# A change to a kernel

A Trainium2 kernel in Tile for eight cores. Each change is traced through the code before it is run; then its result is given, and at the end why.

## The inputs

From the reference program:

~~~python
kernel_name = 'mk_decoder_postln_d1_seqx_r8_bb0b5a'
~~~

The reference program's inputs, by name, type and shape, before any split over the cores:

~~~text
x: bfloat16 [16, 128, 128]
ctx_1024: bfloat16 [16, 128, 128]
L0_attn_Wq: bfloat16 [128, 128]
L0_attn_bq: bfloat16 [128]
L0_attn_Wk: bfloat16 [128, 128]
L0_attn_bk: bfloat16 [128]
L0_attn_Wv: bfloat16 [128, 128]
L0_attn_bv: bfloat16 [128]
L0_attn_Wo: bfloat16 [128, 128]
L0_attn_bo: bfloat16 [128]
L0_attn_Weq: bfloat16 [128, 128]
L0_attn_beq: bfloat16 [128]
L0_attn_Wek: bfloat16 [128, 128]
L0_attn_bek: bfloat16 [128]
L0_attn_amp_w: bfloat16 [16, 128]
L0_attn_amp_b: bfloat16 [16]
L0_attn_ph_w: bfloat16 [16, 128]
L0_attn_ph_b: bfloat16 [16]
L0_attn_mix_w: bfloat16 [16, 8, 8]
L0_attn_mix_b: bfloat16 [16, 8]
L0_attn_ln_g: bfloat16 [128]
L0_attn_ln_b: bfloat16 [128]
L0_xattn_Wq: bfloat16 [128, 128]
L0_xattn_bq: bfloat16 [128]
L0_xattn_Wk: bfloat16 [128, 128]
L0_xattn_bk: bfloat16 [128]
L0_xattn_Wv: bfloat16 [128, 128]
L0_xattn_bv: bfloat16 [128]
L0_xattn_Wo: bfloat16 [128, 128]
L0_xattn_bo: bfloat16 [128]
L0_ffn_gate_w: bfloat16 [16, 128]
L0_ffn_w1: bfloat16 [16, 128, 64]
L0_ffn_w3: bfloat16 [16, 128, 64]
L0_ffn_w2: bfloat16 [16, 64, 128]
~~~

## The kernel

This version passes the check below.

~~~python
from contextlib import ExitStack
import ml_dtypes
import numpy as np
from concourse import mybir
from concourse.libnrt import PhysicalAddress, get_dma_mask_from_physical, logical_to_physical_core_id
BF = mybir.dt.bfloat16
FH = mybir.dt.float16
F32 = mybir.dt.float32
ALU = mybir.AluOpType
AF = mybir.ActivationFunctionType
ET = mybir.EngineType
P = 128
H = 16
HD = 8
ISC = float(1.0 / np.sqrt(8.0))
RT = float(np.sqrt(128.0))
def input_shard_spec():
    s = (("core_a", "core_b", "hbm"), None, None)
    return {"x": s, "ctx_1024": s}
def _tables():
    p = np.arange(P)
    mask4 = ((p[:, None] % 32) // 8 == np.arange(4)[None, :]).astype(np.float32)
    blk = ((p[:, None] // 8) == np.arange(H)[None, :]).astype(np.float32)
    sel = np.zeros((P, 8, P), np.float32)
    for a in range(8):
        for q in range(P):
            sel[2 * a + q // 64, a, q] = 1.0
    pos = 2 * (p % 64) + p // 64
    dec = 0.5 * np.exp(-0.1 * np.abs(pos[:, None] - pos[None, :]).astype(np.float32))
    bf = ml_dtypes.bfloat16
    return np.concatenate([mask4, blk], axis=1).astype(bf), sel.reshape(P, 1024).astype(bf), dec.astype(np.float32)
def _eps_cols():
    e = 128e-5
    a = np.float16(np.sqrt(e))
    if float(a) ** 2 > e:
        a = np.nextafter(a, np.float16(0))
    b = np.float16(np.sqrt(e - float(a) ** 2))
    return float(a), float(b)
def kernel(tc, ins, outs):
    nc = tc.nc
    out = outs[0]
    V, S, G, T = nc.vector, nc.scalar, nc.gpsimd, nc.tensor
    tb_np, sel_np, dec_np = _tables()
    tb_d = nc.inline_tensor(tb_np, name="c_tb")
    sel_d = nc.inline_tensor(sel_np, name="c_sel")
    dec_d = nc.inline_tensor(dec_np, name="c_dec")
    with (
        tc.sbuf_pool(name="const", bufs=1) as cp,
        tc.sbuf_pool(name="work", bufs=1) as wp,
        tc.sbuf_pool(name="exps", bufs=8) as ep,
        tc.psum_pool(name="sc", bufs=4) as scp,
        tc.psum_pool(name="mm", bufs=4) as mp,
        tc.manual_schedule(),
        ExitStack() as stack,
    ):
        def row(ap):
            return ap.rearrange("(o p) -> o p", o=1)
        def col(ap):
            return ap.rearrange("(p o) -> p o", o=1)
        A = lambda k: ins["L0_attn_" + k]
        X = lambda k: ins["L0_xattn_" + k]
        def load(eng, name, shape, src, dt=BF):
            t = cp.tile(shape, dt, name=name)
            eng.dma_start(out=t[:], in_=src)
            return t
        S.preload_act_table_set("silu_and_others")
        br = cp.tile([P, 672], BF, name="br")
        V.memset(br[:], 0.0)
        ones = cp.tile([P, 256], BF, name="ones")
        V.memset(ones[:], 1.0)
        qb = br[:, 0:512].rearrange("p (i q) -> p i q", i=4)
        apb = br[:, 512:544]
        xvrow = br[:, 544:672]
        sp, gp = nc.sync, nc.gpsimd
        x_sb = load(sp, "x_sb", [P, 2, P], ins["x"][:, :, :].rearrange("b t d -> t b d"))
        ident = cp.tile([P, P], BF, name="ident")
        G.memset(ident[:], 1.0)
        G.affine_select(out=ident[:], in_=ident[:], pattern=[[-1, P]], compare_op=ALU.is_equal, fill=0.0, base=0, channel_multiplier=1)
        Wek = load(sp, "Wek", [P, P], A("Wek")[:, :])
        Weq = load(sp, "Weq", [P, P], A("Weq")[:, :])
        gp.dma_start(out=qb[0:1, 1, :], in_=row(A("bek")[:]))
        gp.dma_start(out=qb[0:1, 0, :], in_=row(A("beq")[:]))
        tb = load(gp, "tb", [P, 20], tb_d[:, :])
        gp.dma_start(out=qb[0:1, 2, :], in_=row(A("bq")[:]))
        Wk = load(sp, "Wk", [P, P], A("Wk")[:, :])
        Wq = load(sp, "Wq", [P, P], A("Wq")[:, :])
        apw = cp.tile([32, P], BF, name="apw")
        sp.dma_start(out=apw[0:16, :], in_=A("amp_w")[:, :])
        sp.dma_start(out=apw[16:32, :], in_=A("ph_w")[:, :])
        gp.dma_start(out=apb[0:1, 0:16], in_=row(A("amp_b")[:]))
        gp.dma_start(out=apb[0:1, 16:32], in_=row(A("ph_b")[:]))
        mixn = load(sp, "mixn", [P, HD], A("mix_w").rearrange("h o d -> (h o) d"))
        dec = load(sp, "dec", [P, P], dec_d[:, :], F32)
        Wv = load(sp, "Wv", [P, P], A("Wv")[:, :])
        rv = cp.tile([P, 384], BF, name="rv")
        bd = cp.tile([P, H, HD], BF, name="bd")
        G.tensor_tensor(bd[:], mixn[:].unsqueeze(1).to_broadcast([P, H, HD]), tb[:, 4:20].unsqueeze(2).to_broadcast([P, H, HD]), ALU.mult)
        G.tensor_copy(rv[:, 0:P], ident[:])
        bvc = load(gp, "bvc", [P, 1], col(A("bv")[:]))
        mbc = load(gp, "mbc", [P, 1], A("mix_b")[:, :].rearrange("h (d o) -> (h d) o", o=1))
        Wo = load(sp, "Wo", [P, P], A("Wo")[:, :])
        c_sb = load(sp, "c_sb", [P, 2, P], ins["ctx_1024"][:, :, :].rearrange("b t d -> t b d"))
        xWk = load(sp, "xWk", [P, P], X("Wk")[:, :])
        xWv = load(sp, "xWv", [P, P], X("Wv")[:, :])
        lnb = load(sp, "lnb", [P, P], row(A("ln_b")[:]).to_broadcast([P, P]))
        lng = load(sp, "lng", [P, P], row(A("ln_g")[:]).to_broadcast([P, P]))
        xWq = load(sp, "xWq", [P, P], X("Wq")[:, :])
        xWo = load(sp, "xWo", [P, P], X("Wo")[:, :])
        gw = load(sp, "gw", [16, P], ins["L0_ffn_gate_w"][:, :])
        boc = load(sp, "boc", [P, 1], col(A("bo")[:]))
        sp.dma_start(out=qb[0:1, 3, :], in_=row(X("bq")[:]))
        sp.dma_start(out=xvrow[0:1, :], in_=row(X("bv")[:]))
        xboc = load(sp, "xboc", [P, 1], col(X("bo")[:]))
        w2 = load(sp, "w2", [P, 8, P], ins["L0_ffn_w2"][:, :, :].rearrange("(a e) i o -> (e i) a o", e=2))
        sel = load(sp, "sel", [P, 8, P], sel_d[:, :].rearrange("e (a q) -> e a q", a=8))
        w1 = load(sp, "w1", [P, 16, 64], ins["L0_ffn_w1"][:, :, :].rearrange("e h i -> h e i"))
        w3 = load(sp, "w3", [P, 16, 64], ins["L0_ffn_w3"][:, :, :].rearrange("e h i -> h e i"))
        pid = cp.tile([P, P], BF, name="pid")
        V.tensor_copy(pid[:].rearrange("p (s t) -> p s t", s=2), ident[:].rearrange("p (t s) -> p s t", s=2))
        nhz = cp.tile([P, 2], F32, name="nhz")
        V.memset(nhz[:, 0:1], -0.5)
        V.memset(nhz[:, 1:2], 0.0)
        nhalf = nhz[:, 0:1]
        vaug = wp.tile([P, 2, H, 9], FH, name="vaug")
        V.memset(vaug[:, :, :, 8:9], 1.0)
        v2aug = wp.tile([P, 2, H, 9], FH, name="v2aug")
        V.memset(v2aug[:, :, :, 8:9], 1.0)
        ea, eb = _eps_cols()
        epsc = cp.tile([P, 2], FH, name="epsc")
        V.memset(epsc[:], 0.0)
        V.memset(epsc[0:1, 0:1], ea)
        V.memset(epsc[0:1, 1:2], eb)
        em = [wp.tile([P, P], BF, name=f"em{b}") for b in range(2)]
        for b in range(2):
            V.memset(em[b][:], 0.0)
        every = wp.tile([64, 2, 8, 256], BF, name="every")
        V.memset(every[:, 0], 0.0)
        S.copy(every[:, 1].rearrange("p r f -> p (r f)").bitcast(F32), nhz[0:64, 1:2].to_broadcast([64, 1024]))
        def tps(srcs, name="ps_t", dt=BF, idn=None):
            ps = mp.tile([P, len(srcs), P], dt, name=name, tag="mm")
            for i, s in enumerate(srcs):
                T.transpose(ps[:, i, : s.shape[0]], s, ident[: s.shape[0], : s.shape[0]])
            return ps
        def flat(t):
            return t.rearrange("p a b -> p (a b)")
        identh = cp.tile([P, P], FH, name="identh")
        V.tensor_copy(identh[:], ident[:])
        cen = cp.tile([P, P], BF, name="cen")
        V.tensor_scalar(cen[:], ident[:], -1.0 / P, None, ALU.add)
        cenh = cp.tile([P, P], FH, name="cenh")
        V.tensor_scalar(cenh[:], ident[:], -1.0 / P, None, ALU.add)
        xT = cp.tile([P, 2, P], BF, name="xT")
        xTf = flat(xT[:])
        psx = mp.tile([P, 2, P], F32, name="psx", tag="mm")
        for b in range(2):
            T.matmul(psx[:, b, :], lhsT=x_sb[:, b, :], rhs=pid[:], start=True, stop=True)
        V.tensor_copy(xT[:], psx[:])
        wA = cp.tile([P, 2, P], BF, name="wA")
        ps = tps([Wek[:], Weq[:]])
        S.copy(wA[:], ps[:])
        idc = cp.tile([P, 2, H, HD], BF, name="idc")
        idf = idc[:].rearrange("p a h d -> p (a h d)")
        i8 = ident[:].rearrange("p (h d) -> p h d", d=8)
        V.tensor_copy(idf[:, 0:P], ident[:])
        V.tensor_copy(idc[:, 1, :, 1:8], i8[:, :, 0:7])
        V.tensor_copy(idc[:, 1, :, 0:1], i8[:, :, 7:8])
        maskrep = cp.tile([P, 4, P], FH, name="maskrep")
        V.tensor_copy(maskrep[:], tb[:, 0:4].unsqueeze(2).to_broadcast([P, 4, P]))
        pek = scp.tile([P, 256], F32, name="pek", tag="sc")
        peq = scp.tile([P, 256], F32, name="peq", tag="sc")
        for i, t in ((0, peq), (1, pek)):
            T.matmul(t[:], lhsT=qb[:, i, :], rhs=ones[:], start=True, stop=False, skip_group_check=True)
        for i, t in ((1, peq), (0, pek)):
            T.matmul(t[:], lhsT=wA[:, i, :], rhs=xTf, start=False, stop=True, skip_group_check=True)
        ekT = wp.tile([P, 256], FH, name="ekT")
        eqT = wp.tile([P, 256], FH, name="eqT")
        qT = wp.tile([P, 256], FH, name="qT")
        kT = wp.tile([P, 256], FH, name="kT")
        eqm = [wp.tile([P, 4, P], FH, name=f"eqm{b}") for b in range(2)]
        qm = [wp.tile([P, 4, P], FH, name=f"qm{b}") for b in range(2)]
        q2m = [wp.tile([P, 4, P], FH, name=f"q2m{b}") for b in range(2)]
        def masked(eng, dst, src):
            eng.tensor_tensor(dst[:], src.unsqueeze(1).to_broadcast([P, 4, P]), maskrep[:], ALU.mult)
        S.copy(eqT[:], peq[:])
        wA2 = cp.tile([P, 2, P], BF, name="wA2")
        ps = tps([Wk[:], Wq[:]])
        S.copy(wA2[:], ps[:])
        S.copy(ekT[:], pek[:])
        masked(V, eqm[0], eqT[:, 0:P])
        ps = tps([apw[:]])
        apT = cp.tile([P, 32], BF, name="apT")
        S.copy(apT[:], ps[:, 0, 0:32])
        pq_ = mp.tile([P, 2, 256], F32, name="pq_", tag="mm")
        sct = {}
        ctxt = {}
        def hslice(j):
            return slice(32 * j, 32 * j + 32)
        def E(b, j):
            sc = scp.tile([P, 4, P], F32, name="sc", tag="sc")
            sct[b, j] = sc
            T.matmul(sc[:], lhsT=ekT[hslice(j), b * P : b * P + P], rhs=eqm[b][hslice(j)], start=True, stop=False, skip_group_check=True)
        def M(b, j):
            sc = sct[b, j]
            V.tensor_tensor(sc[:], sc[:], dec[:].unsqueeze(1).to_broadcast([P, 4, P]), ALU.mult)
        exs = {}
        def SM(b, j):
            sc = sct[b, j]
            T.matmul(sc[:], lhsT=kT[hslice(j), b * P : b * P + P], rhs=qm[b][hslice(j)], start=False, stop=True, skip_group_check=True)
        def EX(b, j):
            ex = ep.tile([P, 4, P], BF, name="ex")
            exs[b, j] = ex
            S.activation(ex[:], sct[b, j][:], AF.Exp, scale=ISC)
        def AVn(b):
            ctxt[b] = mp.tile([P, H, 9], F32, name="ctx", tag="mm")
        def AV(b, j, va):
            for h in range(4):
                T.matmul(ctxt[b][:, 4 * j + h, :], lhsT=exs[b, j][:, h, :], rhs=va[:, b, 4 * j + h, :], start=True, stop=True)
        def CS(b):
            for j in range(4):
                sc = scp.tile([P, 4, P], F32, name="sc", tag="sc")
                T.matmul(sc[:], lhsT=k2T[hslice(j), b * P : b * P + P], rhs=q2m[b][hslice(j)], start=True, stop=True, skip_group_check=True)
                sct[b, j] = sc
        def CX(b, j):
            ex = ep.tile([P, 4, P], BF, name="ex")
            exs[b, j] = ex
            S.activation(ex[:], sct[b, j][:], AF.Exp, scale=ISC)
        rall = wp.tile([P, 4, H], F32, name="rall")
        t12 = wp.tile([P, 2, 2, H, HD], F32, name="t12")
        D = {}
        def n1(b, slot, name):
            ctx = ctxt[b]
            r = rall[:, slot, :]
            V.reciprocal(r, ctx[:, :, 8:9].rearrange("p h o -> p (h o)"))
            cn = wp.tile([P, H, HD], FH, name="cn_" + name)
            V.tensor_tensor(cn[:], ctx[:, :, 0:8], r.unsqueeze(2).to_broadcast([P, H, HD]), ALU.mult)
            D["cn", name] = cn
        def nT(name):
            pt = mp.tile([P, P], FH, name="pt", tag="mm")
            T.transpose(pt[:], D["cn", name][:].rearrange("p h d -> p (h d)"), identh[:])
            D["pt", name] = pt
        def n2(name, eng=None):
            ct = wp.tile([P, P], FH, name="ct_" + name)
            (S.copy if eng is S else V.tensor_copy)(ct[:], D["pt", name][:])
            D["ct", name] = ct
        def opre(name, res_l, res_r, bc):
            po = mp.tile([P, 130], F32, name="po", tag="mm")
            T.matmul(po[:, 128:130], lhsT=ones[:, 0:P], rhs=epsc[:], start=True, stop=True, skip_group_check=True)
            T.matmul(po[:, 0:P], lhsT=res_l, rhs=res_r, start=True, stop=False, skip_group_check=True)
            T.matmul(po[:, 0:P], lhsT=bc[:].to_broadcast([P, P]), rhs=cen[:], start=False, stop=False, skip_group_check=True)
            D["po", name] = po
        def opr(name, wo):
            T.matmul(D["po", name][:, 0:P], lhsT=D["ct", name][:], rhs=wo, start=False, stop=True, skip_group_check=True)
        def rstd(name):
            po = D["po", name]
            junk = wp.tile([P, 130], BF, name="jk_" + name)
            ss = wp.tile([P, 1], F32, name="ss_" + name)
            S.activation(junk[:], po[:], AF.Square, accum_out=ss[:])
            rs = wp.tile([P, 1], F32, name="rs_" + name)
            G.tensor_tensor(rs[:], ss[:], nhalf, ALU.pow)
            D["rs", name] = rs
        x1T = wp.tile([P, 2, P], FH, name="x1T")
        x2T = wp.tile([P, 2, P], FH, name="x2T")
        res = wp.tile([P, 2, P], BF, name="res")
        def z1(b):
            z = wp.tile([P, P], F32, name=f"z{b}")
            V.tensor_tensor(z[:], D["po", f"s{b}"][:, 0:P], lngs[:], ALU.mult)
            D["z", b] = z
        def z2(b):
            z = D["z", b]
            V.scalar_tensor_tensor(z[:], z[:], D["rs", f"s{b}"][:], xb[:, b, :], ALU.mult, ALU.add)
        def z3(b):
            st = wp.tile([P, 6], F32, name=f"st{b}")
            V.bn_stats(st[:], D["z", b][:])
            D["st", b] = st
        def z4(b):
            mv = wp.tile([P, 2], F32, name=f"mv{b}")
            V.bn_aggr(mv[:], D["st", b][:])
            D["mv", b] = mv
        def z5(b):
            ve = wp.tile([P, 1], F32, name=f"ve{b}")
            V.tensor_scalar(ve[:], D["mv", b][:, 1:2], 1e-5, None, ALU.add)
            r2 = wp.tile([P, 1], F32, name=f"r2{b}")
            G.tensor_tensor(r2[:], ve[:], nhalf, ALU.pow)
            D["r2", b] = r2
        def x1n(b):
            x1 = wp.tile([P, P], FH, name=f"x1{b}")
            V.tensor_scalar(x1[:], D["z", b][:], D["mv", b][:, 0:1], D["r2", b][:], ALU.subtract, ALU.mult)
            pt = mp.tile([P, P], FH, name="pt", tag="mm")
            T.transpose(pt[:], x1[:], identh[:])
            D["pt", f"x1{b}"] = pt
        def x1t(b):
            V.tensor_copy(x1T[:, b, :], D["pt", f"x1{b}"][:])
            pq2 = mp.tile([P, P], F32, name="pq2", tag="mm")
            T.matmul(pq2[:], lhsT=qb[:, 3, :], rhs=ones[:, 0:P], start=True, stop=False)
            T.matmul(pq2[:], lhsT=xWqT[:], rhs=x1T[:, b, :], start=False, stop=True)
            D["pq2", b] = pq2
        def q2(b):
            masked(V, q2m[b], D["pq2", b][:])
        def x2n(b):
            x2 = wp.tile([P, P], FH, name=f"x2{b}")
            V.tensor_scalar(x2[:], D["po", f"c{b}"][:, 0:P], D["rs", f"c{b}"][:], RT, ALU.mult, ALU.mult)
            pt = mp.tile([P, P], FH, name="pt", tag="mm")
            T.transpose(pt[:], x2[:], identh[:])
            D["pt", f"x2{b}"] = pt
        def x2t(b):
            V.tensor_copy(x2T[:, b, :], D["pt", f"x2{b}"][:])
        def g1(b):
            pl = mp.tile([P, 16], F32, name="pl", tag="mm")
            T.matmul(pl[:], lhsT=x2T[:, b, :], rhs=gwT[:], start=True, stop=True)
            m8 = wp.tile([P, 8], F32, name=f"m8{b}")
            V.max(m8[:], pl[:])
            t = wp.tile([P, 16], F32, name=f"t{b}")
            S.activation(t[:], pl[:], AF.Tanh, scale=-1.0, bias=m8[:, 0:1])
            D["g", b] = (pl, m8, t)
        def g2(b):
            pl, m8, t = D["g", b]
            dn = wp.tile([P, 16], F32, name=f"dn{b}")
            V.tensor_scalar(dn[:], t[:], 1.0, None, ALU.add)
            V.reciprocal(dn[:], dn[:])
            V.scalar_tensor_tensor(dn[:], t[:], 1.0, dn[:], ALU.subtract, ALU.mult)
            ev = wp.tile([P, 16], F32, name=f"ev{b}")
            sm = wp.tile([P, 1], F32, name=f"sm{b}")
            V.scalar_tensor_tensor(ev[:], pl[:], m8[:, 3:4], dn[:], ALU.is_ge, ALU.mult, accum_out=sm[:])
            V.reciprocal(sm[:], sm[:])
            V.tensor_scalar(em[b][:, 0:16], ev[:], sm[:], None, ALU.mult)
        def g3(b):
            pt = mp.tile([P, P], BF, name="pt", tag="mm")
            T.transpose(pt[:], em[b][:], ident[:])
            scT = wp.tile([P, P], BF, name=f"scT{b}")
            V.tensor_copy(scT[:], pt[:])
            D["scT", b] = scT
        def gu(b, c):
            for n, w in (("g", w1), ("u", w3)):
                t = scp.tile([P, 4, P], F32, name=n, tag="sc")
                D[n, b, c] = t
                for k in range(4):
                    a = 4 * c + k
                    T.matmul(t[:, k, :], lhsT=w[:, 2 * a : 2 * a + 2, :].rearrange("p e i -> p (e i)"), rhs=x2T[:, b, :], start=True, stop=True)
        def silu(b, c):
            sg = wp.tile([P, 4, P], BF, name=f"sg{b}{c}")
            S.activation(sg[:], D["g", b, c][:], AF.Silu)
            D["sg", b, c] = sg
        def uev(b, c):
            ue = wp.tile([P, 4, P], BF, name=f"ue{b}{c}")
            S.copy(ue[:], D["u", b, c][:])
            D["ue", b, c] = ue
        def mulu(b, c):
            sg = D["sg", b, c]
            u = D["ue", b, c] if ("ue", b, c) in D else D["u", b, c]
            V.tensor_tensor(sg[:], sg[:], u[:], ALU.mult)
        def pbm(b, c):
            pb = mp.tile([P, 4, P], F32, name="pb", tag="mm")
            for k in range(4):
                T.matmul(pb[:, k, :], lhsT=sel[:, 4 * c + k, :], rhs=D["scT", b][:], start=True, stop=True)
            D["pb", b, c] = pb
        def actm(b, c):
            act = wp.tile([P, 4, P], BF, name=f"act{b}{c}")
            V.tensor_tensor(act[:], D["sg", b, c][:], D["pb", b, c][:], ALU.mult)
            D["act", b, c] = act
        def fpre(b):
            po = mp.tile([P, 130], F32, name="po", tag="mm")
            T.matmul(po[:, 128:130], lhsT=ones[:, 0:P], rhs=epsc[:], start=True, stop=True, skip_group_check=True)
            T.matmul(po[:, 0:P], lhsT=x2T[:, b, :], rhs=cenh[:], start=True, stop=False, skip_group_check=True)
            D["po", f"f{b}"] = po
        def w2m(b, c):
            po = D["po", f"f{b}"]
            for k in range(4):
                T.matmul(po[:, 0:P], lhsT=D["act", b, c][:, k, :], rhs=w2c[:, 4 * c + k, :], start=False, stop=c == 1 and k == 3, skip_group_check=True)
        def fin(b):
            V.tensor_scalar(res[:, b, :], D["po", f"f{b}"][:, 0:P], D["rs", f"f{b}"][:], RT, ALU.mult, ALU.mult)
        def send(b):
            recv = cc.sems[b]
            for arm in tc.SwitchCoreId([ET.Pool], n=128):
                rank = arm.logical % 8
                base = arm.logical - rank
                phys = [logical_to_physical_core_id(base + r, arm.node_id_4, trn_type="TRN2") for r in range(8)]
                masks = [get_dma_mask_from_physical(p, phys[0]) for p in phys]
                pa = PhysicalAddress.from_phys(phys[0])
                for i in range(2):
                    cc.remote_dma(every[:, b, rank, i * P : i * P + P], res[64 * i : 64 * i + 64, b, :], remote_sem=recv,
                                  pid=pa.pnc, routing_id=pa.rid, dma_engine_mask=masks[rank])
                if rank == 0:
                    cc.wait_inc(recv, 2 * sum(bin(m).count("1") for m in masks), acquire=[every[:]])
            ov = out[:, :, :].rearrange("(r b) (p s) d -> b p r (s d)", b=2, s=2)
            st = (nc.scalar if b else nc.sync).dma_start(out=ov[b], in_=every[:, b])
            if b == 1:
                tc.declare_no_dep(st.ins, D["store"], reason="the two stores write disjoint rows of out")
            D["store"] = st.ins
        cc = stack.enter_context(tc.collective(replica_groups=[list(range(8))], shared_outs=[every[:]], sems=2))
        T.matmul(pq_[:, 1, :], lhsT=wA2[:, 0, :], rhs=xTf, start=True, stop=True, skip_group_check=True)
        T.matmul(pq_[:, 0, :], lhsT=wA2[:, 1, :], rhs=xTf, start=True, stop=False, skip_group_check=True)
        T.matmul(pq_[:, 0, :], lhsT=qb[:, 2, :], rhs=ones[:], start=False, stop=True, skip_group_check=True)
        E(0, 0)
        psm = mp.tile([P, 256], F32, name="psm", tag="mm")
        T.matmul(psm[:], lhsT=bd[:].rearrange("p h d -> p (h d)"), rhs=idf, start=True, stop=True)
        V.tensor_copy(rv[:, P:384], psm[:])
        pap = mp.tile([P, 2, 2, 16], F32, name="pap", tag="mm")
        for b in range(2):
            o = pap[:, b].rearrange("p a h -> p (a h)")
            T.matmul(o, lhsT=xT[:, b, :], rhs=apT[:], start=True, stop=False, skip_group_check=True)
            T.matmul(o, lhsT=ones[:, 0:P], rhs=apb, start=False, stop=True, skip_group_check=True)
        E(0, 1)
        psv = mp.tile([P, 384], F32, name="psv", tag="mm")
        T.matmul(psv[:], lhsT=Wv[:], rhs=rv[:], start=True, stop=True)
        E(0, 2)
        E(0, 3)
        S.copy(kT[:], pq_[:, 1, :])
        S.copy(qT[:], pq_[:, 0, :])
        ta = wp.tile([P, 2, 16], F32, name="ta")
        th = wp.tile([P, 2, 16], F32, name="th")
        s1 = wp.tile([P, 2, 16], F32, name="s1")
        s2 = wp.tile([P, 2, 16], F32, name="s2")
        S.activation(th[:], pap[:, :, 1, :], AF.Tanh)
        S.activation(ta[:], pap[:, :, 0, :], AF.Tanh, scale=0.5)
        S.activation(s1[:], th[:], AF.Sin, scale=3.1415925)
        S.activation(s2[:], th[:], AF.Sin, scale=3.1415925 / 2)
        wV = cp.tile([P, 384], FH, name="wV")
        S.copy(wV[:], psv[:])
        S.preload_act_table_set("exp_and_others")
        masked(G, eqm[1], eqT[:, P:256])
        c12 = wp.tile([P, 2, 2, 16], F32, name="c12")
        aa = wp.tile([P, 2, 16], F32, name="aa")
        G.tensor_scalar(aa[:], ta[:], 1.0, 0.15, ALU.add, ALU.mult)
        G.tensor_tensor(s2[:], s2[:], s2[:], ALU.mult)
        G.tensor_scalar(s2[:], s2[:], -2.0, 1.0, ALU.mult, ALU.add)
        G.tensor_tensor(c12[:, :, 0, :], s2[:], aa[:], ALU.mult)
        G.tensor_tensor(c12[:, :, 1, :], s1[:], aa[:], ALU.mult)
        lngs = cp.tile([P, P], F32, name="lngs")
        G.tensor_scalar(lngs[:], lng[:], RT, None, ALU.mult)
        M(0, 0)
        masked(V, qm[0], qT[:, 0:P])
        pvs = [mp.tile([P, 384], F32, name="pv", tag="mm") for _ in range(2)]
        def pvpre(b):
            pv = pvs[b]
            T.matmul(pv[:], lhsT=bvc[:].to_broadcast([P, P]), rhs=rv[:], start=True, stop=False, skip_group_check=True)
            T.matmul(pv[:, 128:384], lhsT=mbc[:].to_broadcast([P, P]), rhs=idf, start=False, stop=False, skip_group_check=True)
        def pvm(b):
            T.matmul(pvs[b][:], lhsT=xT[:, b, :], rhs=wV[:], start=False, stop=True, skip_group_check=True)
        SM(0, 0)
        M(0, 1)
        EX(0, 0)
        M(0, 2)
        SM(0, 1)
        EX(0, 1)
        pvpre(0)
        pvm(0)
        M(0, 3)
        SM(0, 2)
        E(1, 0)
        masked(V, qm[1], qT[:, P:256])
        EX(0, 2)
        SM(0, 3)
        EX(0, 3)
        def vmix1(b):
            V.tensor_tensor(t12[:, b], pvs[b][:, 128:384].rearrange("p (a h d) -> p (a h) d", a=2, d=8),
                            c12[:, b].rearrange("p a h -> p (a h)").unsqueeze(2).to_broadcast([P, 32, 8]), ALU.mult)
            G.tensor_tensor(t12[:, b, 0], t12[:, b, 0], t12[:, b, 1], ALU.add)
        def vmix3(b):
            V.tensor_tensor(vaug[:, b, :, 0:8], pvs[b][:, 0:128].rearrange("p (h d) -> p h d", d=8), t12[:, b, 0], ALU.add)
        vmix1(0)
        E(1, 1)
        M(1, 0)
        SM(1, 0)
        EX(1, 0)
        vmix3(0)
        M(1, 1)
        E(1, 2)
        SM(1, 1)
        EX(1, 1)
        wOc = cp.tile([P, P], FH, name="wOc")
        psw = mp.tile([P, P], F32, name="psw", tag="mm")
        T.matmul(psw[:], lhsT=Wo[:], rhs=cen[:], start=True, stop=True)
        AVn(0)
        for j in range(4):
            AV(0, j, vaug)
        E(1, 3)
        M(1, 2)
        n1(0, 0, "s0")
        SM(1, 2)
        EX(1, 2)
        S.copy(wOc[:], psw[:])
        nT("s0")
        M(1, 3)
        SM(1, 3)
        EX(1, 3)
        n2("s0")
        opre("s0", xT[:, 0, :], cen[:], boc)
        opr("s0", wOc[:])
        pvpre(1)
        pvm(1)
        vmix1(1)
        rstd("s0")
        w2t = cp.tile([P, 8, 64], F32, name="w2t")
        w2s = cp.tile([P, 8, 1], F32, name="w2s")
        G.tensor_tensor(w2t[:], w2[:, :, 0:64], w2[:, :, 64:128], ALU.add)
        for n in (32, 16, 8, 4, 2):
            G.tensor_tensor(w2t[:, :, 0:n], w2t[:, :, 0:n], w2t[:, :, n : 2 * n], ALU.add)
        G.tensor_tensor(w2s[:], w2t[:, :, 0:1], w2t[:, :, 1:2], ALU.add)
        G.tensor_scalar(w2s[:], w2s[:], 1.0 / P, None, ALU.mult)
        psb = mp.tile([P, 2, P], F32, name="psb", tag="mm")
        T.matmul(psb[:], lhsT=pid[:], rhs=x_sb[:], start=True, stop=False)
        T.matmul(psb[:], lhsT=ident[:], rhs=lnb[:].unsqueeze(1).to_broadcast([P, 2, P]), start=False, stop=True)
        xb = wp.tile([P, 2, P], F32, name="xb")
        S.copy(xb[:], psb[:])
        z1(0)
        vmix3(1)
        AVn(1)
        for j in range(4):
            AV(1, j, vaug)
        wB = cp.tile([P, 2, P], BF, name="wB")
        ps = tps([xWk[:], xWv[:]])
        S.copy(wB[:], ps[:])
        cT = cp.tile([P, 2, P], BF, name="cT")
        ps = tps([c_sb[:, 0, :], c_sb[:, 1, :]])
        S.copy(cT[:], ps[:])
        z2(0)
        n1(1, 1, "s1")
        z3(0)
        nT("s1")
        z4(0)
        z5(0)
        n2("s1")
        opre("s1", xT[:, 1, :], cen[:], boc)
        opr("s1", wOc[:])
        rstd("s1")
        psw = tps([xWq[:]])
        xWqT = cp.tile([P, P], BF, name="xWqT")
        S.copy(xWqT[:], psw[:, 0, :])
        x1n(0)
        z1(1)
        x1t(0)
        z2(1)
        z3(1)
        q2(0)
        z4(1)
        z5(1)
        pk2 = mp.tile([P, 256], F32, name="pk2", tag="mm")
        T.matmul(pk2[:], lhsT=wB[:, 0, :], rhs=flat(cT[:]), start=True, stop=True)
        k2T = wp.tile([P, 256], FH, name="k2T")
        S.copy(k2T[:], pk2[:])
        CS(0)
        pv2 = mp.tile([P, 2, P], F32, name="pv2", tag="mm")
        for b in range(2):
            T.matmul(pv2[:, b, :], lhsT=ones[:, 0:P], rhs=xvrow, start=True, stop=False, skip_group_check=True)
            T.matmul(pv2[:, b, :], lhsT=cT[:, b, :], rhs=wB[:, 1, :], start=False, stop=True, skip_group_check=True)
        x1n(1)
        x1t(1)
        w2c = cp.tile([P, 8, P], FH, name="w2c")
        G.tensor_tensor(w2c[:], w2[:], w2s[:].to_broadcast([P, 8, P]), ALU.subtract)
        for j in range(4):
            CX(0, j)
        V.tensor_copy(v2aug[:, :, :, 0:8], pv2[:].rearrange("p b (h d) -> p b h d", d=8))
        q2(1)
        AVn(0)
        for j in range(4):
            AV(0, j, v2aug)
        CS(1)
        xWoc = cp.tile([P, P], FH, name="xWoc")
        psw = mp.tile([P, P], F32, name="psw", tag="mm")
        T.matmul(psw[:], lhsT=xWo[:], rhs=cen[:], start=True, stop=True)
        S.copy(xWoc[:], psw[:])
        psw = tps([gw[:]])
        gwT = cp.tile([P, 16], BF, name="gwT")
        S.activation(gwT[:], psw[:, 0, 0:16], AF.Copy, scale=0.5)
        n1(0, 2, "c0")
        nT("c0")
        n2("c0")
        opre("c0", x1T[:, 0, :], cenh[:], xboc)
        opr("c0", xWoc[:])
        CX(1, 0)
        CX(1, 1)
        rstd("c0")
        CX(1, 2)
        CX(1, 3)
        S.preload_act_table_set("silu_and_others")
        x2n(0)
        AVn(1)
        for j in range(4):
            AV(1, j, v2aug)
        x2t(0)
        n1(1, 3, "c1")
        g1(0)
        nT("c1")
        gu(0, 0)
        n2("c1")
        opre("c1", x1T[:, 1, :], cenh[:], xboc)
        opr("c1", xWoc[:])
        gu(0, 1)
        silu(0, 0)
        rstd("c1")
        uev(0, 0)
        g2(0)
        g3(0)
        x2n(1)
        x2t(1)
        pbm(0, 0)
        silu(0, 1)
        uev(0, 1)
        g1(1)
        mulu(0, 0)
        gu(1, 0)
        actm(0, 0)
        pbm(0, 1)
        silu(1, 0)
        uev(1, 0)
        gu(1, 1)
        g2(1)
        mulu(0, 1)
        g3(1)
        pbm(1, 0)
        silu(1, 1)
        uev(1, 1)
        actm(0, 1)
        fpre(0)
        w2m(0, 0)
        w2m(0, 1)
        mulu(1, 0)
        actm(1, 0)
        pbm(1, 1)
        rstd("f0")
        mulu(1, 1)
        fpre(1)
        w2m(1, 0)
        actm(1, 1)
        fin(0)
        send(0)
        w2m(1, 1)
        rstd("f1")
        fin(1)
        send(1)
~~~

## The check

Each version is built for the chip and then run in the instruction-level simulator with its race detector on. The run must end, and the outputs must be finite and agree with the reference within bounds. A version can fail by a data race, a semaphore race, a deadlock, NaN or inf, wrong values, a read of memory that it has not written, or a refusal by the build. The simulator fills memory that was never written with NaN and refuses most reads of bytes that still belong to an earlier tile. Tile gives a tile its slot at its first write; tiles of one tag take their slots in the order in which the code first writes them, while other ready work may be reordered; a deadlock over slots is found when the kernel is built.

## Change 1, to the kernel above

~~~diff
--- before.py
+++ after.py
@@ -81,7 +81,6 @@
         gp.dma_start(out=qb[0:1, 1, :], in_=row(A("bek")[:]))
         gp.dma_start(out=qb[0:1, 0, :], in_=row(A("beq")[:]))
         tb = load(gp, "tb", [P, 20], tb_d[:, :])
-        gp.dma_start(out=qb[0:1, 2, :], in_=row(A("bq")[:]))
         Wk = load(sp, "Wk", [P, P], A("Wk")[:, :])
         Wq = load(sp, "Wq", [P, P], A("Wq")[:, :])
         apw = cp.tile([32, P], BF, name="apw")
@@ -89,6 +88,7 @@
         sp.dma_start(out=apw[16:32, :], in_=A("ph_w")[:, :])
         gp.dma_start(out=apb[0:1, 0:16], in_=row(A("amp_b")[:]))
         gp.dma_start(out=apb[0:1, 16:32], in_=row(A("ph_b")[:]))
+        gp.dma_start(out=qb[0:1, 2, :], in_=row(A("bq")[:]))
         mixn = load(sp, "mixn", [P, HD], A("mix_w").rearrange("h o d -> (h o) d"))
         dec = load(sp, "dec", [P, P], dec_d[:, :], F32)
         Wv = load(sp, "Wv", [P, P], A("Wv")[:, :])
@@ -184,8 +184,8 @@
         S.copy(eqT[:], peq[:])
         wA2 = cp.tile([P, 2, P], BF, name="wA2")
         ps = tps([Wk[:], Wq[:]])
+        S.copy(ekT[:], pek[:])
         S.copy(wA2[:], ps[:])
-        S.copy(ekT[:], pek[:])
         masked(V, eqm[0], eqT[:, 0:P])
         ps = tps([apw[:]])
         apT = cp.tile([P, 32], BF, name="apT")
@@ -387,36 +387,37 @@
                 tc.declare_no_dep(st.ins, D["store"], reason="the two stores write disjoint rows of out")
             D["store"] = st.ins
         cc = stack.enter_context(tc.collective(replica_groups=[list(range(8))], shared_outs=[every[:]], sems=2))
-        T.matmul(pq_[:, 1, :], lhsT=wA2[:, 0, :], rhs=xTf, start=True, stop=True, skip_group_check=True)
-        T.matmul(pq_[:, 0, :], lhsT=wA2[:, 1, :], rhs=xTf, start=True, stop=False, skip_group_check=True)
-        T.matmul(pq_[:, 0, :], lhsT=qb[:, 2, :], rhs=ones[:], start=False, stop=True, skip_group_check=True)
-        E(0, 0)
+        pap = mp.tile([P, 2, 2, 16], F32, name="pap", tag="mm")
         psm = mp.tile([P, 256], F32, name="psm", tag="mm")
-        T.matmul(psm[:], lhsT=bd[:].rearrange("p h d -> p (h d)"), rhs=idf, start=True, stop=True)
-        V.tensor_copy(rv[:, P:384], psm[:])
-        pap = mp.tile([P, 2, 2, 16], F32, name="pap", tag="mm")
+        for j in range(4):
+            E(0, j)
         for b in range(2):
             o = pap[:, b].rearrange("p a h -> p (a h)")
             T.matmul(o, lhsT=xT[:, b, :], rhs=apT[:], start=True, stop=False, skip_group_check=True)
             T.matmul(o, lhsT=ones[:, 0:P], rhs=apb, start=False, stop=True, skip_group_check=True)
-        E(0, 1)
+        T.matmul(psm[:], lhsT=bd[:].rearrange("p h d -> p (h d)"), rhs=idf, start=True, stop=True)
+        T.matmul(pq_[:, 1, :], lhsT=wA2[:, 0, :], rhs=xTf, start=True, stop=True, skip_group_check=True)
+        T.matmul(pq_[:, 0, :], lhsT=wA2[:, 1, :], rhs=xTf, start=True, stop=False, skip_group_check=True)
+        T.matmul(pq_[:, 0, :], lhsT=qb[:, 2, :], rhs=ones[:], start=False, stop=True, skip_group_check=True)
         psv = mp.tile([P, 384], F32, name="psv", tag="mm")
         T.matmul(psv[:], lhsT=Wv[:], rhs=rv[:], start=True, stop=True)
-        E(0, 2)
-        E(0, 3)
-        S.copy(kT[:], pq_[:, 1, :])
-        S.copy(qT[:], pq_[:, 0, :])
         ta = wp.tile([P, 2, 16], F32, name="ta")
         th = wp.tile([P, 2, 16], F32, name="th")
         s1 = wp.tile([P, 2, 16], F32, name="s1")
         s2 = wp.tile([P, 2, 16], F32, name="s2")
         S.activation(th[:], pap[:, :, 1, :], AF.Tanh)
         S.activation(ta[:], pap[:, :, 0, :], AF.Tanh, scale=0.5)
+        S.copy(rv[:, P:384], psm[:])
+        S.copy(kT[:], pq_[:, 1, :])
         S.activation(s1[:], th[:], AF.Sin, scale=3.1415925)
         S.activation(s2[:], th[:], AF.Sin, scale=3.1415925 / 2)
+        S.copy(qT[:], pq_[:, 0, :])
         wV = cp.tile([P, 384], FH, name="wV")
         S.copy(wV[:], psv[:])
         S.preload_act_table_set("exp_and_others")
+        wOc = cp.tile([P, P], FH, name="wOc")
+        psw = mp.tile([P, P], F32, name="psw", tag="mm")
+        T.matmul(psw[:], lhsT=Wo[:], rhs=cen[:], start=True, stop=True)
         masked(G, eqm[1], eqT[:, P:256])
         c12 = wp.tile([P, 2, 2, 16], F32, name="c12")
         aa = wp.tile([P, 2, 16], F32, name="aa")
@@ -436,20 +437,19 @@
             T.matmul(pv[:, 128:384], lhsT=mbc[:].to_broadcast([P, P]), rhs=idf, start=False, stop=False, skip_group_check=True)
         def pvm(b):
             T.matmul(pvs[b][:], lhsT=xT[:, b, :], rhs=wV[:], start=False, stop=True, skip_group_check=True)
+        M(0, 1)
         SM(0, 0)
-        M(0, 1)
+        SM(0, 1)
         EX(0, 0)
         M(0, 2)
-        SM(0, 1)
         EX(0, 1)
         pvpre(0)
         pvm(0)
         M(0, 3)
         SM(0, 2)
-        E(1, 0)
+        SM(0, 3)
         masked(V, qm[1], qT[:, P:256])
         EX(0, 2)
-        SM(0, 3)
         EX(0, 3)
         def vmix1(b):
             V.tensor_tensor(t12[:, b], pvs[b][:, 128:384].rearrange("p (a h d) -> p (a h) d", a=2, d=8),
@@ -458,38 +458,6 @@
         def vmix3(b):
             V.tensor_tensor(vaug[:, b, :, 0:8], pvs[b][:, 0:128].rearrange("p (h d) -> p h d", d=8), t12[:, b, 0], ALU.add)
         vmix1(0)
-        E(1, 1)
-        M(1, 0)
-        SM(1, 0)
-        EX(1, 0)
-        vmix3(0)
-        M(1, 1)
-        E(1, 2)
-        SM(1, 1)
-        EX(1, 1)
-        wOc = cp.tile([P, P], FH, name="wOc")
-        psw = mp.tile([P, P], F32, name="psw", tag="mm")
-        T.matmul(psw[:], lhsT=Wo[:], rhs=cen[:], start=True, stop=True)
-        AVn(0)
-        for j in range(4):
-            AV(0, j, vaug)
-        E(1, 3)
-        M(1, 2)
-        n1(0, 0, "s0")
-        SM(1, 2)
-        EX(1, 2)
-        S.copy(wOc[:], psw[:])
-        nT("s0")
-        M(1, 3)
-        SM(1, 3)
-        EX(1, 3)
-        n2("s0")
-        opre("s0", xT[:, 0, :], cen[:], boc)
-        opr("s0", wOc[:])
-        pvpre(1)
-        pvm(1)
-        vmix1(1)
-        rstd("s0")
         w2t = cp.tile([P, 8, 64], F32, name="w2t")
         w2s = cp.tile([P, 8, 1], F32, name="w2s")
         G.tensor_tensor(w2t[:], w2[:, :, 0:64], w2[:, :, 64:128], ALU.add)
@@ -497,13 +465,43 @@
             G.tensor_tensor(w2t[:, :, 0:n], w2t[:, :, 0:n], w2t[:, :, n : 2 * n], ALU.add)
         G.tensor_tensor(w2s[:], w2t[:, :, 0:1], w2t[:, :, 1:2], ALU.add)
         G.tensor_scalar(w2s[:], w2s[:], 1.0 / P, None, ALU.mult)
+        E(1, 0)
+        E(1, 1)
+        vmix3(0)
+        M(1, 0)
+        M(1, 1)
+        E(1, 2)
+        E(1, 3)
+        pvpre(1)
+        pvm(1)
+        SM(1, 0)
+        SM(1, 1)
+        EX(1, 0)
+        S.copy(wOc[:], psw[:])
+        M(1, 2)
+        EX(1, 1)
+        AVn(0)
+        for j in range(4):
+            AV(0, j, vaug)
+        M(1, 3)
+        vmix1(1)
+        n1(0, 0, "s0")
+        SM(1, 2)
+        SM(1, 3)
+        EX(1, 2)
+        nT("s0")
+        vmix3(1)
+        n2("s0")
+        opre("s0", xT[:, 0, :], cen[:], boc)
+        opr("s0", wOc[:])
+        EX(1, 3)
+        rstd("s0")
         psb = mp.tile([P, 2, P], F32, name="psb", tag="mm")
         T.matmul(psb[:], lhsT=pid[:], rhs=x_sb[:], start=True, stop=False)
         T.matmul(psb[:], lhsT=ident[:], rhs=lnb[:].unsqueeze(1).to_broadcast([P, 2, P]), start=False, stop=True)
         xb = wp.tile([P, 2, P], F32, name="xb")
         S.copy(xb[:], psb[:])
         z1(0)
-        vmix3(1)
         AVn(1)
         for j in range(4):
             AV(1, j, vaug)
~~~

### Trace

1. The hunks, in order.
 - (a) The DMA of `bq` into `qb[0:1, 2, :]` moves later on the gpsimd queue, behind the `apb` loads.
 - (b) `S.copy(ekT...)` and `S.copy(wA2...)` swap places.
 - (c) The projection block is reordered. `pap` and `psm` are declared first, the four `E(0, j)` run together, and then come `pap`, `psm`, `pq_` and `psv`. `V.tensor_copy(rv[:, P:384], psm[:])` becomes `S.copy(rv[:, P:384], psm[:])` at another place, and `kT` and `qT` move among the activations. `wOc`/`psw` moves up. Tags `mm` and `sc` (4 slots each), tile `rv`.
 - (d) `M(0, 1)`, `SM(0, 1)`, `SM(0, 3)` move, and `E(1, 0)` leaves this stretch.
 - (e) The batch-1 score block is rewritten after the `w2s` reduction. `vmix3(1)` moves ahead of `psb`.

2. Hunk (a): does `bq` still land before its use? The reader is `T.matmul(pq_[:, 0, :], lhsT=qb[:, 2, :], ...)`, in the code long after the moved DMA. The zeros under it come from `V.memset(br[:], 0.0)`, which is earlier still. The traced write precedes the read, so the generated wait covers it.

3. Hunk (b): both copies read PSUM tiles already written (`pek`, and `ps` of `Wk`, `Wq`). `wA2` is first read at `pq_` and `ekT` first at `E(0, 0)`, both later. The swap only changes order on ScalarE.

4. Hunk (c), `sc` slots: `peq` takes 0, `pek` 1, `E(0,0)` 2, `E(0,1)` 3. `E(0,2)` needs `peq` free, whose reader is `S.copy(eqT[:], peq[:])`. `E(0,3)` needs `pek` free, read by `S.copy(ekT[:], pek[:])`. Both readers stand before the E calls and need none of them, so four E calls in a row do not block.

5. Hunk (c), `mm` slots by first write: `psx` 0, `ps` (wA) 1, `ps` (wA2) 2, `ps` (apT) 3, `pap` 0, `psm` 1, `pq_` 2, `psv` 3, `psw` 0, `pv[0]` 1. `pap` needs the `xT` copy, `psm` the `wA` copy, `pq_` the `wA2` copy, `psv` the `apT` copy: all earlier. `psw` needs the `th` and `ta` activations, `pv[0]` needs the `rv` copy from `psm`; both come earlier in the code too. No cycle.

6. Hunk (c), contents of `rv`. The tile is `[P, 384]`. Its writers in the new code are `G.tensor_copy(rv[:, 0:P], ident[:])`, covering columns 0 to 127, and `S.copy(rv[:, P:384], psm[:])`, covering 128 to 383. Does the second precede every read? The new text reads, in order: `T.matmul(psm[:], ...)`, three `pq_` matmuls, `T.matmul(psv[:], lhsT=Wv[:], rhs=rv[:], ...)`, the allocations of `ta` to `s2`, two Tanh activations, and only then `S.copy(rv[:, P:384], psm[:])`.
 The old `V.tensor_copy` stood above the `psv` matmul and is deleted. So the matmul consumes 384 columns of which 256 have no earlier writer: `const` has one buffer, the name `rv` is allocated once, and no memset touches it.

7. Could the tracking still order the copy first? Dependencies follow the traced order. With the read traced first, the pair becomes write-after-read: the ScalarE copy waits for the `psv` matmul. That removes a race and guarantees that the matmul sees the bytes unwritten on every schedule. There is no deadlock: the matmul waits on no part of the copy.

8. Consequence: columns 128 to 383 of `psv` are computed from unwritten fill. They go by `S.copy(wV[:], psv[:])` into `wV`, by `pvm` into `pvs`, then through `vmix1` to `t12` and `vaug`. With NaN fill the whole attention result would be NaN. The faulty event itself is the moving-operand read.

9. Hunk (d): `SM(0, 1)` follows `M(0, 1)`, and `SM(0, 3)` follows `M(0, 3)`; `qm[0]` and `kT` are written above. The accumulation keeps its order E, M, SM, EX, so those pairs hold.

10. Hunk (e): `E(1, j)` needs `EX(0, j)`, all traced earlier. `pv[1]` takes slot 2 after the `kT`/`qT` copies, `ctx` slot 3 after `wV`, `pt` slot 1 after `vmix3(0)`, `po` slot 0 after `S.copy(wOc[:], psw[:])`, `psb` slot 3 after `n1(0, ...)`, the next `ctx` slot 2 after `vmix3(1)`. Every releaser stands earlier, so the rewrite does not hang. The ScalarE read of `psm` is legal: the Trainium skill's PSUM page gives ScalarE reads there.

11. Weighing: the one fault found is certain on every schedule, the read of `rv[:, 128:384]` before its first write. NaN downstream is its consequence, met later. The forecast is a failure as a read of never-written memory, with a NaN report as the nearest alternative.

Verdict before the run: it reads memory that it has not written, or goes out of bounds (chance of passing: 3 in 100).

### Result

The version read memory that it had not written, or went out of bounds.

~~~text
concourse.bass_interp.WorkerFailure: Worker process crashed during simulation: 1 (exit code 1), 2 (exit code 1), 3 (exit code 1), 4 (exit code 1), 5 (exit code 1), 6 (exit code 1), 7 (exit code 1), 8 (exit code 1)
Worker 1 raised RuntimeError: Attempt to read data for sbuf tensor rv_145 (id: 19) accessed memory that's partially uninitialized
(The other workers' errors are in this exception's `raised`, and on stderr.)
~~~

## Trying a fix

Step 6 found this fault. The message's `rv_145` is the `rv` tile, "partially uninitialized" because columns 128 to 383 lack a write when the `psv` matmul reads all 384. A repair must trace `S.copy(rv[:, P:384], psm[:])` first; moving the matmul keeps the new ScalarE order.

~~~diff
--- before.py
+++ after.py
@@ -400,6 +400,4 @@
         T.matmul(pq_[:, 0, :], lhsT=wA2[:, 1, :], rhs=xTf, start=True, stop=False, skip_group_check=True)
         T.matmul(pq_[:, 0, :], lhsT=qb[:, 2, :], rhs=ones[:], start=False, stop=True, skip_group_check=True)
-        psv = mp.tile([P, 384], F32, name="psv", tag="mm")
-        T.matmul(psv[:], lhsT=Wv[:], rhs=rv[:], start=True, stop=True)
         ta = wp.tile([P, 2, 16], F32, name="ta")
         th = wp.tile([P, 2, 16], F32, name="th")
@@ -409,4 +407,6 @@
         S.activation(ta[:], pap[:, :, 0, :], AF.Tanh, scale=0.5)
         S.copy(rv[:, P:384], psm[:])
+        psv = mp.tile([P, 384], F32, name="psv", tag="mm")
+        T.matmul(psv[:], lhsT=Wv[:], rhs=rv[:], start=True, stop=True)
         S.copy(kT[:], pq_[:, 1, :])
         S.activation(s1[:], th[:], AF.Sin, scale=3.1415925)
~~~

The `psv` matmul now follows both writers of `rv` and waits for them. The TensorE and ScalarE orders stay as the change set them, and `psv` still takes its `mm` slot after `pq_` and before `psw`. The copy waits only for `psm` and the Tanh activations for `pap`, all issued before `psv`, so no cycle arises. A second fault in the rewritten batch-1 block is the remaining risk; its slots and operands recount cleanly. Chance of passing: 93 in 100.

The patched version passed the check.

The run confirms that tracing the `psv` matmul after `S.copy(rv[:, P:384], psm[:])` cures the fault; the patched version was not run on a chip. The rest of the change stays, though no run tested a hunk alone. Given up is the chance to run the `psv` matmul before the two Tanh activations finish. Moving the copy above the matmul and the activations would mend it too, but alter the new ScalarE order.

## Why change 1 failed

Tile orders accesses by the order in which the code traces them, so in code like this, outside loops and critical sections, a write traced below its reader can never feed it. Before the change, `V.tensor_copy(rv[:, P:384], psm[:])` stood above the `psv` matmul and protected it.

A chip would be harmed too (not run): by the code, the matmul would take leftover SBUF bytes in 256 columns, which reach `wV`, `pvs` and the attention values.

The trace in hindsight. The forecast was right. Step 6 decided it, by listing the writers of `rv`; step 7 closed the doubt whether tracking could still put the copy first. The result settles the read in step 6; the NaN of step 8 was not reached. The finding of steps 4, 5 and 10 that nothing blocks over slots held: a deadlock over slots is found when the kernel is built, the failing version got as far as the simulation, and the patched version passes.

To carry over. When a change moves a read or a partial write of a tile, list the writers of that tile's columns and check that every column a read takes has a writer above that read in the code, since Tile takes dependencies from code order.
